# A change to a kernel

A Trainium2 kernel in raw Bass. Each change is traced through the code before it is run; then its result is given, and at the end why.

## The inputs

From the reference program:

~~~python
kernel_name = 'mk_xattn_ffn_d2_seqx_r8_913b9a'
~~~

The reference program's inputs, by name, type and shape:

~~~text
x: float32 [2, 256, 128]
ctx_1024: float32 [2, 512, 128]
mask_SxS2_ik0: int32 [256, 512]
L0_xattn_w_q: float32 [128, 128]
L0_xattn_b_q: float32 [128]
L0_xattn_w_k: float32 [128, 128]
L0_xattn_b_k: float32 [128]
L0_xattn_w_v: float32 [128, 128]
L0_xattn_b_v: float32 [128]
L0_xattn_w_out: float32 [128, 128]
L0_xattn_b_out: float32 [128]
L0_ffn_gate_w: float32 [16, 128]
L0_ffn_gate_bias: float32 [16]
L0_ffn_w1: float32 [16, 96, 128]
L0_ffn_w2: float32 [16, 128, 96]
L0_ffn_w3: float32 [16, 96, 128]
L0_ffn_ws1: float32 [96, 128]
L0_ffn_ws2: float32 [128, 96]
L0_ffn_ws3: float32 [96, 128]
L1_xattn_Wq: float32 [128, 128]
L1_xattn_bq: float32 [128]
L1_xattn_Wk: float32 [128, 128]
L1_xattn_bk: float32 [128]
L1_xattn_Wv: float32 [128, 128]
L1_xattn_bv: float32 [128]
L1_xattn_Wo: float32 [128, 128]
L1_xattn_bo: float32 [128]
L1_xattn_ln_g: float32 [128]
L1_xattn_ln_b: float32 [128]
L1_ffn_gate_w: float32 [128, 8]
L1_ffn_w1: float32 [8, 128, 256]
L1_ffn_b1: float32 [8, 256]
L1_ffn_ln1_g: float32 [8, 256]
L1_ffn_ln1_b: float32 [8, 256]
L1_ffn_w2: float32 [8, 256, 128]
L1_ffn_b2: float32 [8, 128]
L1_ffn_ln_g: float32 [128]
L1_ffn_ln_b: float32 [128]
~~~

## The kernel

This version passes the check below. Parts that the changes do not touch are left out, as marked.

~~~python
from contextlib import ExitStack
import numpy as np
import concourse.bass as bass
from concourse import mybir
F32, BF16, I32 = mybir.dt.float32, mybir.dt.bfloat16, mybir.dt.int32
ALU = mybir.AluOpType
ACT = mybir.ActivationFunctionType
AX = mybir.AxisListType
B, S, S2, D = 2, 256, 512, 128
H, DK = 16, 8
QT, KT = S // 128, S2 // 128
PARTS = 3
STACK = PARTS * PARTS * DK
PAD_ROW, MAX_ROW = 64, 96
Q_ROWS = (slice(0, 64), slice(64, STACK))
MG = 2
ROWS_K = MAX_ROW + MG * PARTS
# ... lines 18 to 21 left out
HG = 4
NG = H // HG
VW = 32
WIDE = 96
SCALE = float(DK) ** -0.5
EPS = 1e-5
MASKED = -float(2.0 ** 100)
# ... lines 29 to 34 stand in the diff
PV_LAG = LAG + HG
HEADS = B * H
# ... lines 37 to 40 left out
ROW_NAMES = ["bv0", "bo0", "bv1", "bo1", "lnf_g", "lnf_b"]
COL_BK0, COL_BQ0, COL_BK1, COL_BQ1, COL_LNG, COL_LNB, COL_G1 = 0, 1, 2, 3, 4, 5, 6
COL_B1 = COL_G1 + 2 * E1
NCOLS = COL_B1 + 2 * E1
def attention_ffn_kernel(nc, x, ctxT, mask, maskT, attn_w, cols, rows, gate_bias, ties, ident,
                         gate0, gate1, wg0, wu0, wd0, wsd0, select0, wu1, bu1, wd1, bd1, out):
    ctx = ExitStack()
    with ctx:
        def sb(name, shape, dt=F32):
            return ctx.enter_context(nc.sbuf_tensor(name, shape, dt))
        def sem(name):
            return ctx.enter_context(nc.semaphore(name))
        k_bounce = [nc.dram_tensor(f"k_bounce{i}", [PARTS, 128, S2 + APART], BF16, kind="Internal").ap()
                    for i in range(4)]
        q_bounce = [nc.dram_tensor(f"q_bounce{i}", [PARTS, PARTS, 128, S], BF16, kind="Internal").ap()
                    for i in range(4)]
        x_sb = sb("x_sb", [128, B, QT, D])
        ctxT_sb = sb("ctxT_sb", [128, B, S2])
        probs = sb("probs", [128, 2 * HG, KT * S])
        mask_q = probs[:, 0, :].bitcast(I32).rearrange("p (t k) -> p t k", t=QT)
        mask_k = probs[:, 1, :].bitcast(I32).rearrange("p (t q) -> p t q", t=KT)
# ... lines 62 to 64 left out
        aw = sb("aw", [128, 2, 4, 128])
        W_K, W_Q, W_V, W_O = 0, 1, 2, 3
        col = sb("col", [128, NCOLS])
        row = sb("row", [128, len(ROW_NAMES), D])
        gbias = sb("gbias", [128, E0])
        idf = sb("idf", [128, 128])
# ... lines 71 to 84 left out
        bias_k = sb("bias_k", [128, KT, S], BF16)
        minus_half = sb("minus_half", [128, 4])
        zero = sb("zero", [128, 1])
        k_full = [early[:, i * S2:(i + 1) * S2] for i in range(4)]
        k_rest = [early[:, (4 + i) * S2:(5 + i) * S2] for i in range(4)]
        part_cols = PARTS * S2 // 2
        k_part = [early[:, 8 * S2 + i * part_cols:8 * S2 + (i + 1) * part_cols].bitcast(BF16)
                  .rearrange("p (a s) -> p a s", a=PARTS) for i in range(4)]
        q_rest = sb("q_rest", [128, S])
        q_part = [sb(f"q_part{b}", [128, PARTS, S], BF16) for b in range(B)]
        k_stack = sb("k_stack", [ROWS_K, B, H, S2], BF16)
        q_stack = sb("q_stack", [ROWS_K, B, H, S], BF16)
        v_ext = [sb(f"v_ext{l}", [128, B * KT, H * (DK + 1) + VW - DK - 1]) for l in range(2)]
        v_heads = [v[:, :, 0:H * (DK + 1)].rearrange("p t (h c) -> p t h c", h=H) for v in v_ext]
        row_max = sb("row_max", [128, 2, QT, MG])
        max_rest = sb("max_rest", [128, QT, MG])
        max_part = sb("max_part", [128, 2, QT, 128], BF16)
        pick = sb("pick", [ROWS_K, MG])
        signs = sb("signs", [ROWS_K, MG, 2], BF16)
# ... lines 104 to 109 stand in the diff
        attT = [[sb(f"attT{b}", [128, S]) for b in range(B)],
                [shared_area[:, (2 + b) * S:(3 + b) * S] for b in range(B)]]
        res = [[x_sb[:, b] for b in range(B)]] + [
# ... lines 113 to 116 left out
        norm = {n: [sb(f"norm_{n}{b}", [128, QT, D]) for b in range(B)] for n in ("a0", "f0", "f1")}
# ... lines 118 to 122 left out
        xT = {n: [sb(f"xT_{n}{b}", [128, S]) for b in range(B)] for n in ("a0", "f0")}
# ... lines 124 to 158 left out
        bank = ctx.enter_context(nc.psum_tensor("bank", [128, 8, 512], F32))
        MISC, OUT = 7, 6
        ld = {n: sem(f"ld_{n}") for n in ("ctx0", "ctx1", "x", "aw0", "aw1", "col", "row", "ident", "mask_q", "mask_k",
                                          "router", "wg0", "wu0", "wd0", "sel", "wu1", "wu1_last", "bu1", "wd1")}
        consts_ready = sem("consts_ready")
        half_ready = sem("half_ready")
        v_zeroed = [sem(f"v_zeroed{l}") for l in range(2)]
        ones_ready = sem("ones_ready")
        parts_zeroed = sem("parts_zeroed")
        picked = sem("picked")
        signs_ready = sem("signs_ready")
        k_zeroed = [sem(f"k_zeroed{b}") for b in range(B)]
        q_zeroed = [sem(f"q_zeroed{b}") for b in range(B)]
        k_signed = [sem(f"k_signed{b}") for b in range(B)]
        mask_ready = sem("mask_ready")
# ... lines 174 to 177 left out
        k_proj = sem("k_proj")
        k_evacuated = sem("k_evacuated")
        k_rest_ready = [sem(f"k_rest_ready{i}") for i in range(4)]
        k_second = sem("k_second")
        k_parts = [sem(f"k_parts{i}") for i in range(4)]
# ... lines 183 to 187 left out
        q_parts = [sem(f"q_parts{i}") for i in range(4)]
        q_written = [sem(f"q_written{i}") for i in range(4)]
        q_stacked = [sem(f"q_stacked{i}") for i in range(4)]
        v_proj = sem("v_proj")
        v_copied = [sem(f"v_copied{i}") for i in range(2 * B)]
        v_ready = [sem(f"v_ready{i}") for i in range(2 * B)]
        misc_ready = sem("misc_ready")
        misc_free = sem("misc_free")
        for_max = sem("for_max")
        max_done = sem("max_done")
        max_parts = sem("max_parts")
# ... lines 199 to 208 left out
        xT_ready = {n: sem(f"xT_ready_{n}") for n in xT}
# ... lines 210 to 223 left out
        rstd1_ready = sem("rstd1_ready")
        last_first = sem("last_first")
# ... lines 226 to 231 stand in the diff
        gelu_done = sem("gelu_done")
        down1_done = sem("down1_done")
# ... lines 234 to 239 left out
        use = {}
# ... lines 241 to 255 left out
        def _(pe):
            mm = pe.matmul
            def misc(name):
                if use:
                    pe.wait_ge(misc_free, len(use))
                use[name] = len(use) + 1
            def k_projection(i):
# ... lines 263 to 275 stand in the diff
                last.then_inc(v_proj, 1)
            def transpose_tokens(n, b):
                if n == "a0":
                    pe.wait_ge(ld["ident"], 16)
                pe.wait_ge(normed[n], QT * (b + 1))
                misc(f"xT_{n}{b}")
                for t in range(QT):
                    last = pe.transpose(bank[:, MISC, t * 128:(t + 1) * 128], norm[n][b][:, t, :], idf[:, :])
                last.then_inc(misc_ready, 1)
            def q_projection(l, b):
                n = ("a0", "a1n")[l]
                pe.wait_ge(xT_ready[n], b + 1)
                misc(f"q{l}{b}")
# ... lines 289 to 297 stand in the diff
                    pe.wait_ge(k_stacked[0], 16 * PARTS)
                    pe.wait_ge(q_stacked[0], 16 * len(Q_ROWS))
                if l == 1 and h == 0 and qt == 0:
                    pe.wait_ge(k_stacked[B + b], 16 * PARTS)
                    pe.wait_ge(heads_stacked[b], 16 * len(Q_ROWS))
                if l == 1 and h == HG and qt == 0:
                    pe.wait_ge(q_stacked[B + b], 16 * len(Q_ROWS))
                if n == H and qt == 0:
                    pe.wait_ge(k_stacked[1], 16 * PARTS)
# ... lines 307 to 309 left out
                if n >= 1:
                    pe.wait_ge(max_done, 2 * (n - 1) + qt + 1)
                mm(bank[:, qt, :], q_stack[0:STACK, b, h, qt * 128:(qt + 1) * 128],
                   k_stack[0:STACK, b, h, :], start=True, stop=True).then_inc(for_max, 1)
            def keep_busy(at, count):
                for _ in range(count):
                    mm(bank[:, at, :], idb[:, :], k_part[0][:, 0, :], start=True, stop=True)
# ... lines 317 to 319 left out
            def max_transpose(g):
                pe.wait_ge(max_parts, g + 1)
                if g == 0:
                    pe.wait_ge(consts_ready, 1)
                misc(f"max{g}")
                o = bank[:, MISC, 0:S // 2].bitcast(BF16)
                for t in range(QT):
                    last = pe.transpose(o[:, t * 128:(t + 1) * 128], max_part[:, g % 2, t, :], idb[:, :])
                last.then_inc(misc_ready, 1)
            def score_cols(n, kts):
                l, b, h = n // HEADS, n % HEADS // H, n % H
                if kts[0] == 0:
# ... lines 332 to 344 stand in the diff
                        pe.wait_ge(hid0_ready, B * PAIRS0)
                    if n >= 2:
                        pe.wait_ge(exp_done, n - 1)
                at = 2 + 2 * (n % 2)
                if l == 0:
                    mm(bank[:, at + kts[0] // 2, :], idb[:, :],
                       bias_k[:, kts[0]:kts[0] + 2, :].rearrange("p t q -> p (t q)"), start=True, stop=False)
                for kt in kts:
                    o = bank[:, at + kt // 2, kt % 2 * S:(kt % 2 + 1) * S]
                    last = mm(o, k_stack[:, b, h, kt * 128:(kt + 1) * 128], q_stack[:, b, h, :],
# ... lines 355 to 357 left out
            def values(g, kt):
                l, b = g // (B * NG), g % (B * NG) // NG
                if kt == 0:
                    pe.wait_ge(exp_done, HG * (g + 1))
# ... lines 362 to 368 stand in the diff
                        pe.wait_ge(res_ready[2], QT * B)
                for j in range(HG):
                    h = g % NG * HG + j
                    last = mm(bank[VW * j:VW * (j + 1), OUT, 0:S], v_ext[l][:, b * KT + kt, h * (DK + 1):h * (DK + 1) + VW],
                              probs[:, (g * HG + j) % (2 * HG), kt * S:(kt + 1) * S],
# ... lines 374 to 376 left out
            def o_transpose(g):
# ... lines 378 to 381 left out
                last.then_inc(misc_ready, 1)
            def att_transpose(l, b):
# ... lines 384 to 387 left out
                last.then_inc(misc_ready, 1)
# ... lines 389 to 533 left out
            def attention(l, extra):
                for s in range(HEADS + PV_LAG):
                    n, columns = l * HEADS + s, s in head_of_step[l]
# ... lines 537 to 558 stand in the diff
                        o_transpose(l * B * NG + group_of(s, OUT_TURN_STEP[l]))
                    first = (s - PV_LAG) % HG
                    for kt in ((first,) if l == 1 else (first, first + 1) if first % 2 == 0 else ()):
                        if s >= PV_LAG:
                            values(l * B * NG + (s - PV_LAG) // HG, kt)
                    for at, f in extra:
# ... lines 565 to 585 stand in the diff
                (33, lambda: gate_logits(0, 0)),
                (36, lambda: up0(0, SHARED)),
# ... lines 588 to 688 left out
        def _(dve):
            steps = [0]
            def then(ins):
                steps[0] += 1
                ins.then_inc(dve_step, 1)
                dve.wait_ge(dve_step, steps[0])
# ... lines 695 to 697 left out
            tt, ts, copy = dve.tensor_tensor, dve.tensor_scalar, dve.tensor_copy
# ... lines 699 to 703 left out
            def normalise(n, b, src):
                dve.wait_ge(rstd_ready[n], b + 1)
                for t in range(QT):
                    ins = ts(norm[n][b][:, t, :], src[:, t, :], mean_var[n, b][:, t, 0:1], rstd[n, b][:, t:t + 1],
                             ALU.subtract, ALU.mult)
                    if n in normed:
                        ins.then_inc(normed[n], 1)
                    else:
                        (then if t == QT - 1 else noted)(ins)
            def xT_copy(n, b):
                dve.wait_ge(misc_ready, use[f"xT_{n}{b}"])
# ... lines 715 to 739 stand in the diff
                if g >= 2 and n % MG == 0 and qt == 0:
                    dve.wait_ge(max_parts, g - 1)
                o = row_max[:, g % 2, qt, n % MG:n % MG + 1]
                if 2 * n + qt >= 2:
                    dve.wait_ge(max_done, 2 * n + qt - 1)
                if n == 0:
                    dve.wait_ge(mask_ready, 1)
                if n < HEADS:
                    ins = dve.tensor_tensor_reduce(discard[:, qt, :], bank[:, qt, :], bias_q[:, qt, :], 1.0, LOWEST,
                                                   ALU.add, ALU.max, o)
                else:
                    ins = dve.tensor_reduce(o, bank[:, qt, :], AX.X, ALU.max)
                ins.then_inc(max_done, 1)
            def divide(g):
                l, b = g // (B * NG), g % (B * NG) // NG
                dve.wait_ge(misc_ready, use[f"o{g}"])
                src = bank[:, MISC, 0:S].rearrange("p (t j v) -> p t j v", t=QT, j=HG)
# ... lines 757 to 759 left out
                dve.sem_inc(att_done, 1)
# ... lines 761 to 842 left out
            def gate_shift1(b):
                dve.wait_ge(misc_ready, use[f"gate1{b}"])
                src = bank[:, MISC, 0:QT * E1].rearrange("p (t e) -> p t e", t=QT)
# ... lines 846 to 924 left out
            def accumulate1(b, i):
# ... lines 926 to 930 left out
                for e in range(2):
# ... lines 932 to 938 left out
                    for t in range(QT):
                        at = (e * QT + t) * D
                        dve.scalar_tensor_tensor(out=acc[b][:, t, :], in0=bank[:, at_bank, at:at + D],
                                                 scalar=combine[1][b][:, t, 2 * i + e:2 * i + e + 1], in1=acc[b][:, t, :],
                                                 op0=ALU.mult, op1=ALU.add).then_inc(acc_done, 1)
# ... lines 944 to 946 left out
            def finish(b):
# ... lines 948 to 956 left out
                for t in range(QT):
                    dve.scalar_tensor_tensor(out=result[:, b, t, :], in0=o[:, t, :], scalar=rstd["out", b][:, t:t + 1],
                                             in1=res_bias[3][b][:, t, :], op0=ALU.mult, op1=ALU.add).then_inc(stored_ready, 1)
            def attention(l, extra):
                for s in range(HEADS + PV_LAG):
# ... lines 962 to 973 stand in the diff
                            f()
            def first_k_rest():
                dve.wait_ge(ld["col"], 16)
                dve.wait_ge(k_evacuated, 1)
                dve.scalar_tensor_tensor(out=k_rest[0][:, :], in0=bank[:, 0, :], scalar=col[:, COL_BK0:COL_BK0 + 1],
                                         in1=k_part[0][:, 0, :], op0=ALU.add, op1=ALU.subtract).then_inc(k_rest_ready[0], 1)
            def first_k_third():
                dve.wait_ge(k_second, 1)
                tt(k_part[0][:, 2, :], k_rest[0][:, :], k_part[0][:, 1, :], ALU.subtract).then_inc(k_parts[0], 1)
            def first_q_split():
                bias = col[:, COL_BQ0:COL_BQ0 + 1]
                dve.wait_ge(misc_ready, use["q00"])
                then(ts(q_part[0][:, 0, :], bank[:, MISC, 0:S], bias, None, ALU.add))
                dve.sem_inc(q_early, 1)
                then(dve.scalar_tensor_tensor(out=q_rest[:, :], in0=bank[:, MISC, 0:S], scalar=bias,
                                              in1=q_part[0][:, 0, :], op0=ALU.add, op1=ALU.subtract))
                dve.sem_inc(misc_free, 1)
                first_k_third()
                then(copy(q_part[0][:, 1, :], q_rest[:, :]))
                dve.sem_inc(q_early, 1)
                tt(q_part[0][:, 2, :], q_rest[:, :], q_part[0][:, 1, :], ALU.subtract).then_inc(q_parts[0], 1)
            dve.memset(k_stack[PAD_ROW:MAX_ROW, 0].bitcast(F32), 0.0).then_inc(k_zeroed[0], 1)
            dve.wait_ge(ld["x"], 16)
            norm_stats("a0", 0, x_sb[:, 0])
            dve.wait_ge(var_ready["a0"], QT)
            norm_stats("a0", 1, x_sb[:, 1])
            dve.wait_ge(ld["ident"], 16)
            own = idf[MAX_ROW:ROWS_K, MAX_ROW:ROWS_K].rearrange("p (j a) -> p j a", j=MG)
            dve.tensor_reduce(pick[MAX_ROW:ROWS_K, :], own, AX.X, ALU.add).then_inc(picked, 1)
            normalise("a0", 0, x_sb[:, 0])
            dve.wait_ge(picked, 1)
            ts(signs[MAX_ROW:ROWS_K, :, :], pick[MAX_ROW:ROWS_K, :].unsqueeze(2).to_broadcast([ROWS_K - MAX_ROW, MG, 2]),
# ... lines 1006 to 1021 stand in the diff
                (31.5, lambda: xT_copy("f0", 0)),
# ... lines 1023 to 1048 left out
            stats0(0)
            c_copy(0, 1)
# ... lines 1051 to 1058 stand in the diff
            head_max(HEADS + 0, 0)
            head_max(HEADS + 0, 1)
            head_max(HEADS + 1, 0)
            head_max(HEADS + 1, 1)
            hidden0(1, 5)
            head_max(HEADS + 2, 0)
            head_max(HEADS + 2, 1)
            attention(1, [
# ... lines 1067 to 1074 stand in the diff
                (31.5, lambda: xT_copy("f1", 0)),
                (33.5, lambda: gate_shift1(0)),
# ... lines 1077 to 1115 left out
            finish(1)
        @block.scalar
# ... lines 1118 to 1127 stand in the diff
            act.dma_start(aw[:, 0], attn_w[:, 0]).then_inc(ld["aw0"], 16)
            act.dma_start(col[:, :], cols).then_inc(ld["col"], 16)
            act.dma_start(aw[:, 1], attn_w[:, 1]).then_inc(ld["aw1"], 16)
# ... lines 1131 to 1134 left out
            act.copy(k_stack[PAD_ROW:MAX_ROW, 1].bitcast(F32),
                     zero[PAD_ROW:MAX_ROW, :].unsqueeze(2).to_broadcast([MAX_ROW - PAD_ROW, H, S2 // 2])).then_inc(k_zeroed[1], 1)
            act.wait_ge(ld["col"], 16)
            def v_copy(i, at):
                l, b = divmod(i, B)
                act.wait_ge(v_proj, i + 1)
# ... lines 1141 to 1162 stand in the diff
                pair = signs[MAX_ROW:ROWS_K, :, :].rearrange("p j c -> p (j c)").bitcast(F32)
                act.copy(k_stack[MAX_ROW:ROWS_K, b, half * n:(half + 1) * n].rearrange("p (g j) s -> p g (j s)", j=MG).bitcast(F32)
# ... lines 1165 to 1172 stand in the diff
                act.copy(sel[0:PARTS * E0, :, :], sel_f[:, :, :]).then_inc(sel_ready, 1)
            def max_copy(g):
                b, h = g % (HEADS // MG) // (H // MG), g % (H // MG) * MG
                act.wait_ge(misc_ready, use[f"max{g}"])
                act.copy(q_stack[MAX_ROW:ROWS_K, b, h:h + MG, :],
                         bank[MAX_ROW:ROWS_K, MISC, 0:S // 2].bitcast(BF16).unsqueeze(1)
                         .to_broadcast([ROWS_K - MAX_ROW, MG, S])).then_inc(max_copied, 1)
                act.wait_ge(max_copied, g + 1)
                act.sem_inc(misc_free, 1)
            def exponentials(n):
                g = n // HG
                if n == 0:
                    act.wait_ge(mask_ready, 2)
# ... lines 1186 to 1196 left out
            def gate_exponential(l, b):
                e, src = (E0, bank[:, MISC, 0:QT * E0].rearrange("p (t e) -> p t e", t=QT)) if l == 0 else \
# ... lines 1199 to 1234 left out
            def normalise1(b, i):
# ... lines 1236 to 1241 left out
                for e in range(2):
                    for t in (0, 1) if w in BOTH_ON_ACT else (1,):
                        k = 2 * t + e
                        act.activation(hn1[:, w % 2, t, e, :], bank[:, 2 * (w % 2) + t, e * H1:(e + 1) * H1], ACT.Identity,
                                       bias=shift1[:, w % 2, k:k + 1], scale=rs1[:, w % 2, k:k + 1]).then_inc(norm1_done[t], 1)
            def query_tokens(b):
                act.wait_ge(misc_ready, use[f"xT_a1n{b}"])
                act.activation(xT["a1n"][b][:, :], bank[:, MISC, 0:S], ACT.Identity, bias=col[:, COL_LNB:COL_LNB + 1],
# ... lines 1250 to 1263 stand in the diff
                act.wait_ge(xT_ready["f1"], B)
                act.sem_inc(misc_free, 1)
            def with_one(b):
                act.wait_ge(xT_ready["f1"], b + 1)
                act.wait_ge(ones_ready, B)
                act.copy(xT_one[b][0:REST, :], xT["f1"][b][0:REST, :]).then_inc(xT_one_ready, 1)
            def gelu1(b, i):
# ... lines 1271 to 1273 left out
                for e in range(2):
                    for half in range(2):
                        k = 2 * e + half
                        c = 2 * (2 * i + e) + half
                        act.wait_ge(tr1_ready, 4 * w + 2 * e + 2)
                        act.activation(hid1[:, w % 2, k, :], bank[:, 4 + e, half * S:(half + 1) * S], ACT.Gelu,
# ... lines 1280 to 1287 stand in the diff
            ])
            for i in range(4):
# ... lines 1290 to 1299 left out
            silu(0, 5)
            silu(1, SHARED)
# ... lines 1302 to 1309 stand in the diff
            silu(1, 5)
            load_table(3, ACT.Exp)
# ... lines 1312 to 1319 stand in the diff
                (39, lambda: gelu1(0, 0)),
            ])
# ... lines 1322 to 1340 left out
        def _(pool):
            steps = [0]
            def then(ins):
                steps[0] += 1
                ins.then_inc(pool_step, 1)
                pool.wait_ge(pool_step, steps[0])
# ... lines 1347 to 1353 left out
            def add_row(s, b, name):
# ... lines 1355 to 1362 left out
                pool.tensor_tensor(res_bias[s][b][:, :, :], res[s][b], r, ALU.add).then_inc(res_bias_ready[s], 1)
# ... lines 1364 to 1366 left out
            def q_zero(b):
                pool.memset(q_stack[PAD_ROW:MAX_ROW, b].bitcast(F32), 0.0).then_inc(q_zeroed[b], 1)
                pool.wait_ge(q_zeroed[b], 1)
            pool.wait_ge(half_ready, 2)
            pool.wait_ge(parts_zeroed, 1)
            q_zero(0)
            root("a0", 0)
            pool.wait_ge(rstd_ready["a0"], 1)
            root("a0", 1)
            pool.wait_ge(ld["ident"], 16)
            pool.tensor_copy(idb[:, :], idf[:, :]).then_inc(consts_ready, 1)
            for b in range(B):
                pool.memset(xT_one[b][:, :], 1.0).then_inc(ones_ready, 1)
            for l in range(2):
                pool.memset(v_ext[l][:, :, H * (DK + 1):], 0.0).then_inc(v_zeroed[l], 1)
                pool.memset(v_heads[l][:, :, :, DK], 1.0).then_inc(v_zeroed[l], 1)
            def v_bias(i):
                l, b = divmod(i, B)
                pool.wait_ge(v_copied[i], 1)
                pool.wait_ge(ld["row"], 16)
                v = v_heads[l][:, b * KT:(b + 1) * KT, :, 0:DK]
                bias = row[:, ROW_NAMES.index(f"bv{l}"), :].rearrange("p (h d) -> p h d", h=H)
                pool.tensor_tensor(v, v, bias.unsqueeze(1).to_broadcast([128, KT, H, DK]), ALU.add)\
                    .then_inc(v_ready[i], 1)
            def max_split(g):
                pool.wait_ge(max_done, 2 * MG * (g + 1))
                if g >= 2:
                    pool.wait_ge(misc_ready, use[f"max{g - 2}"])
                m = row_max[:, g % 2, :, :]
                own = max_part[:, g % 2, :, MAX_ROW:ROWS_K].rearrange("p t (j a) -> p t j a", j=MG)
                part = [own[:, :, :, a] for a in range(PARTS)]
# ... lines 1398 to 1401 left out
            def k_split(i, part):
                if part == 0:
                    pool.wait_ge(k_evacuated, i + 1)
                    pool.tensor_tensor(k_rest[i][:, :], k_full[i][:, :], k_part[i][:, 0, :], ALU.subtract)\
                        .then_inc(k_rest_ready[i], 1)
                elif part == 1:
                    pool.wait_ge(k_rest_ready[i], 1)
                    then(pool.tensor_copy(k_part[i][:, 1, :], k_rest[i][:, :]))
                else:
                    pool.tensor_tensor(k_part[i][:, 2, :], k_rest[i][:, :], k_part[i][:, 1, :], ALU.subtract)\
                        .then_inc(k_parts[i], 1)
# ... lines 1413 to 1423 left out
            def maxima(groups, extra):
                for g in groups:
                    max_split(g)
# ... lines 1427 to 1439 stand in the diff
                (6, lambda: add_row(0, 0, "bo0")),
                (7, lambda: v_bias(2)),
# ... lines 1442 to 1483 left out
        def _(sp):
            sp.dma_start(ctxT_sb[:, 0], ctxT[:, 0]).then_inc(ld["ctx0"], 16)
            sp.dma_start(x_sb[:, :, :, :], x.rearrange("b (t p) d -> p b t d", p=128)).then_inc(ld["x"], 16)
            sp.dma_start(idf[:, :], ident).then_inc(ld["ident"], 16)
            sp.dma_start(ctxT_sb[:, 1], ctxT[:, 1]).then_inc(ld["ctx1"], 16)
            sp.dma_start(mask_q[:, :, :], mask.rearrange("(t p) k -> p t k", p=128)).then_inc(ld["mask_q"], 16)
            sp.dma_start(mask_k[:, :, :], maskT.rearrange("(t p) q -> p t q", p=128)).then_inc(ld["mask_k"], 16)
            def k_out(i):
                sp.wait_ge(k_parts[i], 1)
                sp.dma_start(k_bounce[i][:, :, 0:S2].rearrange("a p s -> p a s"), k_part[i][:, :, :]).then_inc(k_written[i], 16)
            def k_in(i, heads, signal):
                sp.wait_ge(k_written[i], 16)
                sp.wait_ge(k_zeroed[i % B], 1)
# ... lines 1497 to 1507 stand in the diff
                for rows in Q_ROWS:
                    sp.dma_start(q_stack[rows, i % B, heads, :],
                                 q_bounce[i].rearrange("i j (d h) s -> (i j d) h s", h=H)[rows, heads, :]).then_inc(signal, 16)
            def first_q_out(parts):
                for i in parts:
                    if i < PARTS - 1:
                        sp.wait_ge(q_early, i + 1)
                    else:
# ... lines 1516 to 1526 stand in the diff
            first_q_out((1, 2))
            k_in(0, slice(0, HG), first_stacked)
            q_in(0, slice(0, HG), first_stacked)
            k_in(0, slice(HG, 2 * HG), second_stacked)
            q_in(0, slice(HG, 2 * HG), second_stacked)
# ... lines 1532 to 1538 stand in the diff
            sp.dma_start(g0_sb[:, :], gate0).then_inc(ld["router"], 16)
            sp.dma_start(g1_sb[:, :], gate1).then_inc(ld["router"], 16)
            sp.dma_start(gbias[:, :], gate_bias.to_broadcast([128, E0])).then_inc(ld["router"], 16)
# ... lines 1542 to 1547 left out
            k_out(2)
            k_out(3)
# ... lines 1550 to 1563 stand in the diff
            sp.dma_start(wu1_sb[REST:D, :, :].rearrange("p e n -> p (e n)"),
                         bu1.rearrange("(o p) c -> o (p c)", o=1)).then_inc(ld["bu1"], 16)
# ... lines 1566 to 1569 left out
def kernel(**inputs):
# ... lines 1571 to 1583 left out
    rows = np.stack([a[n] for n in ("L0_xattn_b_v", "L0_xattn_b_out", "L1_xattn_bv", "L1_xattn_bo",
# ... lines 1585 to 1619 left out
~~~

## The check

Each version is built for the chip and then run in the instruction-level simulator with its race detector on. The run must end, and the outputs must be finite and agree with the reference within bounds. A version can fail by a data race, a semaphore race, a deadlock, NaN or inf, wrong values, a read of memory that it has not written, or a refusal by the build. The simulator fills memory that was never written with NaN and refuses most reads of bytes that still belong to an earlier tile. The race detector takes semaphore waits and drains, with what follows from them, as order. Queue order serves between TensorE's matmuls and transposes, except in the row-tile case below; on another engine it does not order a compute instruction's write after an earlier compute instruction's read, whatever the distance. It also counts as data races, when nothing orders them, two engines on one PSUM bank and 32-partition quadrant, reads included; two matmuls from different row tiles of one tiling mode into one bank and quadrant; and two Pool instructions in which different Q7 cores both read or both write the same 16 partitions, the cores being counted from each operand's start partition. A wait on an engine's compute instruction covers its earlier compute instructions. Most reads of SBUF or PSUM bytes last written under another tensor's name are refused, padding included.

## Change 1, to the kernel above

~~~diff
--- before.py
+++ after.py
@@ -29,6 +29,7 @@
 LOWEST = -3.0e38
 NOWHERE, TAKEN = 3.3e38, 3.2e38
 APART = 32
+K_BANK = (0, 2, 3, 7)
 LAG = 5
 BEGUN = 3
 FIRST_LAGS = (3, 3, 4, 4)
@@ -104,6 +105,9 @@
         table = sb("table", [128, 8])
         discard = sb("discard", [128, QT, S2], BF16)
         o_sb = sb("o_sb", [128, 2, S])
+        q_direct = o_sb[:, 0, :]
+        k_direct = k_full[0]
+        bias_direct = sb("bias_direct", [128, 2])
         rden = sb("rden", [128, QT, HG])
         att = [[sb(f"att{b}", [128, QT, D]) for b in range(B)],
                [shared_area[:, b * S:(b + 1) * S].rearrange("p (t d) -> p t d", t=QT) for b in range(B)]]
@@ -226,6 +230,9 @@
         q_first = sem("q_first")
         q_rest_ready = sem("q_rest_ready")
         q_second = sem("q_second")
+        direct_made = sem("direct_made")
+        direct_bias = sem("direct_bias")
+        direct_ready = sem("direct_ready")
         norm1_done = [sem(f"norm1_done{t}") for t in range(QT)]
         q_early = sem("q_early")
         tr1_ready = sem("tr1_ready")
@@ -263,13 +270,40 @@
                 l, b = divmod(i, B)
                 pe.wait_ge(ld[f"ctx{b}"], 16)
                 pe.wait_ge(ld[f"aw{l}"], 16)
-                mm(bank[:, i, :], aw[:, l, W_K, :], ctxT_sb[:, b, :], start=True, stop=True).then_inc(k_proj, 1)
+                if i == 3:
+                    misc("k3")
+                mm(bank[:, K_BANK[i], :], aw[:, l, W_K, :], ctxT_sb[:, b, :], start=True, stop=True)\
+                    .then_inc(misc_ready if i == 3 else k_proj, 1)
+            def by_head(w):
+                return w.rearrange("p (d i j) -> p j i d", d=DK, j=HG)
+            def direct_k():
+                mm(bank[:, 1, :], by_head(aw[:, 0, W_K, :]), ctxT_sb[:, 0, :], start=True, stop=True).then_inc(direct_made, 1)
+            def direct_biases():
+                pe.wait_ge(ld["ident"], 16)
+                pe.wait_ge(ld["col"], 16)
+                mm(bank[:, 5, 0:2], by_head(idf[:, :]), col[:, COL_BK0:COL_BQ0 + 1], start=True, stop=True).then_inc(direct_made, 1)
+            def direct_q():
+                pe.wait_ge(xT_ready["a0"], 1)
+                mm(bank[:, OUT, 0:S], by_head(aw[:, 0, W_Q, :]), xT["a0"][0][:, :], start=True, stop=True).then_inc(direct_made, 1)
+            def direct_rows(n, qt):
+                if n == 0:
+                    pe.wait_ge(direct_ready, 2)
+                    pe.wait_ge(k_rest_ready[0], 1)
+                else:
+                    pe.wait_ge(max_done, 2 * (n - 1) + qt + 1)
+                rows = slice(n * 32, n * 32 + DK)
+                mm(bank[:, qt, :], q_direct[rows, qt * 128:(qt + 1) * 128], k_direct[rows, :], start=True, stop=True)\
+                    .then_inc(for_max, 1)
             def v_projection(i, at):
                 l, b = divmod(i, B)
                 pe.wait_ge(ld[f"ctx{b}"], 16)
                 pe.wait_ge(ld[f"aw{l}"], 16)
-                if at == 3:
-                    pe.wait_ge(k_evacuated, 4)
+                if i == 1:
+                    pe.wait_ge(direct_ready, 2)
+                if i == 2:
+                    pe.wait_ge(direct_bias, 1)
+                if i == 3:
+                    pe.wait_ge(k_evacuated, 2)
                 for t in range(KT):
                     last = mm(bank[:, at, t * D:(t + 1) * D], ctxT_sb[:, b, t * 128:(t + 1) * 128],
                               aw[:, l, W_V, :], start=True, stop=True)
@@ -289,9 +323,8 @@
                 mm(bank[:, MISC, 0:S], aw[:, l, W_Q, :], xT[n][b][:, :], start=True, stop=True).then_inc(misc_ready, 1)
             def score_rows(n, qt):
                 l, b, h = n // HEADS, n % HEADS // H, n % H
-                if n == 0 and qt == 0:
+                if n == BEGUN and qt == 0:
                     pe.wait_ge(first_stacked, 16 * (PARTS + len(Q_ROWS)))
-                    pe.wait_ge(k_evacuated, 2)
                 if n == HG and qt == 0:
                     pe.wait_ge(second_stacked, 16 * (PARTS + len(Q_ROWS)))
                 if n == 2 * HG and qt == 0:
@@ -332,13 +365,15 @@
                     if n % MG == 0:
                         pe.wait_ge(max_copied, n // MG + 1)
                     if n == 0:
-                        pe.wait_ge(k_signed[0], 2)
-                        pe.wait_ge(k_evacuated, 4)
+                        pe.wait_ge(k_signed[0], 1)
+                        pe.wait_ge(k_evacuated, 3)
                         pe.wait_ge(mask_ready, 2)
                         pe.wait_ge(v_copied[3], 1)
                     if n == 1:
                         pe.wait_ge(v_copied[0], 1)
-                        pe.wait_ge(v_copied[1], 1)
+                        pe.wait_ge(v_copied[2], 1)
+                    if n == H // 2:
+                        pe.wait_ge(k_signed[0], 2)
                     if n == H:
                         pe.wait_ge(k_signed[1], 2)
                     if n == HEADS:
@@ -362,7 +397,7 @@
                     if g % NG == 0:
                         pe.wait_ge(v_ready[g // NG], 1)
                     if g == 0:
-                        pe.wait_ge(v_copied[2], 1)
+                        pe.wait_ge(v_copied[1], 1)
                     if g >= 1:
                         pe.wait_ge(o_copied, g)
                     if g == B * NG:
@@ -537,22 +572,18 @@
                     m = l * HEADS + head_of_step[l].get(s, 0)
                     transposes = s % MG == 1 and 0 <= (s - 3) // MG < HEADS // MG
                     at_once = columns and m == n - MG - 1
-                    rows = l * BEGUN <= s < HEADS
+                    rows = BEGUN <= s < HEADS
                     if rows:
                         score_rows(n, 0)
-                    if l == 0 and s < FIRST_LAGS[0]:
-                        keep_busy(5, 2)
                     if transposes and at_once:
                         max_transpose(l * HEADS // MG + (s - 3) // MG)
                         score_rows(n, 1)
-                        keep_busy(5, 2 if s == FIRST_LAGS[0] else 0)
+                        keep_busy(5, 2 if l == 1 and s == FIRST_LAGS[0] else 0)
                     if columns:
                         score_cols(m, range(0, KT // 2))
                         score_cols(m, range(KT // 2, KT))
                     if rows and not (transposes and at_once):
                         score_rows(n, 1)
-                    if l == 0 and s < FIRST_LAGS[0]:
-                        keep_busy(5, 2)
                     if transposes and not at_once:
                         max_transpose(l * HEADS // MG + (s - 3) // MG)
                     if group_of(s, OUT_TURN_STEP[l]) in range(B * NG - 1):
@@ -565,21 +596,28 @@
                         if at == s:
                             f()
             k_projection(0)
+            direct_k()
             v_projection(0, 4)
+            direct_biases()
             transpose_tokens("a0", 0)
             q_projection(0, 0)
+            direct_q()
             k_projection(1)
+            direct_rows(0, 0)
             k_projection(2)
-            k_projection(3)
-            transpose_tokens("a0", 1)
-            v_projection(1, 5)
-            q_projection(0, 1)
-            v_projection(2, OUT)
-            v_projection(3, 3)
+            direct_rows(0, 1)
+            v_projection(1, OUT)
+            direct_rows(1, 0)
+            v_projection(2, 5)
+            direct_rows(1, 1)
+            v_projection(3, 2)
+            direct_rows(2, 0)
+            direct_rows(2, 1)
             pe.wait_ge(consts_ready, 1)
-            pe.wait_ge(v_copied[1], 1)
-            keep_busy(5, 5)
             attention(0, [
+                (4, lambda: transpose_tokens("a0", 1)),
+                (6, lambda: q_projection(0, 1)),
+                (10, lambda: k_projection(3)),
                 (27, lambda: att_transpose(0, 0)),
                 (29, lambda: out_projection(0, 0)),
                 (31, lambda: transpose_tokens("f0", 0)),
@@ -715,25 +753,17 @@
                 then(copy(xT[n][b][:, :], bank[:, MISC, 0:S]))
                 dve.sem_inc(xT_ready[n], 1)
                 dve.sem_inc(misc_free, 1)
-            def q_split(l, b):
-                i = l * B + b
-                c = COL_BQ0
-                dve.wait_ge(misc_ready, use[f"q{l}{b}"])
-                then(ts(q_part[b][:, 0, :], bank[:, MISC, 0:S], col[:, c:c + 1], None, ALU.add))
-                then(dve.scalar_tensor_tensor(out=q_rest[:, :], in0=bank[:, MISC, 0:S], scalar=col[:, c:c + 1],
-                                              in1=q_part[b][:, 0, :], op0=ALU.add, op1=ALU.subtract))
+            def q_remainder(i):
+                l, b = divmod(i, B)
+                c = (COL_BQ0, COL_BQ1)[l]
+                dve.wait_ge(q_first, i)
+                dve.scalar_tensor_tensor(out=q_rest[:, :], in0=bank[:, MISC, 0:S], scalar=col[:, c:c + 1],
+                                         in1=q_part[b][:, 0, :], op0=ALU.add, op1=ALU.subtract).then_inc(q_rest_ready, 1)
+                dve.wait_ge(q_rest_ready, i)
                 dve.sem_inc(misc_free, 1)
-                then(copy(q_part[b][:, 1, :], q_rest[:, :]))
-                tt(q_part[b][:, 2, :], q_rest[:, :], q_part[b][:, 1, :], ALU.subtract).then_inc(q_parts[i], 1)
-            def q_remainder(b):
-                dve.wait_ge(q_first, b + 1)
-                dve.scalar_tensor_tensor(out=q_rest[:, :], in0=bank[:, MISC, 0:S], scalar=col[:, COL_BQ1:COL_BQ1 + 1],
-                                         in1=q_part[b][:, 0, :], op0=ALU.add, op1=ALU.subtract).then_inc(q_rest_ready, 1)
-                dve.wait_ge(q_rest_ready, b + 1)
-                dve.sem_inc(misc_free, 1)
-            def q_third(b):
-                dve.wait_ge(q_second, b + 1)
-                tt(q_part[b][:, 2, :], q_rest[:, :], q_part[b][:, 1, :], ALU.subtract).then_inc(q_parts[B + b], 1)
+            def q_third(i):
+                dve.wait_ge(q_second, i)
+                tt(q_part[i % B][:, 2, :], q_rest[:, :], q_part[i % B][:, 1, :], ALU.subtract).then_inc(q_parts[i], 1)
             def head_max(n, qt):
                 dve.wait_ge(for_max, 2 * n + qt + 1)
                 g = n // MG
@@ -962,12 +992,12 @@
                     n = l * HEADS + s
                     if group_of(s - 1, OUT_TURN_STEP[l]) in range(B * NG - 1):
                         divide(l * B * NG + group_of(s - 1, OUT_TURN_STEP[l]))
-                    if l * BEGUN <= s < HEADS:
+                    if BEGUN <= s < HEADS:
                         head_max(n, 0)
                     for at, f in extra:
                         if at == s - 0.5:
                             f()
-                    if l * BEGUN <= s < HEADS:
+                    if BEGUN <= s < HEADS:
                         head_max(n, 1)
                     for at, f in extra:
                         if at == s:
@@ -1006,16 +1036,20 @@
                -1.0, None, ALU.mult).then_inc(signs_ready, 1)
             first_k_rest()
             first_q_split()
-            normalise("a0", 1, x_sb[:, 1])
-            xT_copy("a0", 1)
             dve.wait_ge(ld["mask_q"], 16)
             ts(bias_q[:, :, :], mask_q[:, :, :], 0.0, MASKED, ALU.is_equal, ALU.mult).then_inc(mask_ready, 1)
-            q_split(0, 1)
-            def column_bias():
-                dve.wait_ge(ld["mask_k"], 16)
-                ts(bias_k[:, :, :], mask_k[:, :, :], 0.0, MASKED, ALU.is_equal, ALU.mult).then_inc(mask_ready, 1)
+            head_max(0, 0)
+            head_max(0, 1)
+            head_max(1, 0)
+            head_max(1, 1)
+            dve.wait_ge(ld["mask_k"], 16)
+            ts(bias_k[:, :, :], mask_k[:, :, :], 0.0, MASKED, ALU.is_equal, ALU.mult).then_inc(mask_ready, 1)
+            head_max(2, 0)
+            head_max(2, 1)
             attention(0, [
-                (2, lambda: column_bias()),
+                (3, lambda: normalise("a0", 1, x_sb[:, 1])),
+                (6.5, lambda: q_remainder(1)),
+                (7.5, lambda: q_third(1)),
                 (27.5, lambda: attT_copy(0, 0)),
                 (29.5, lambda: add_attention(0, 0)),
                 (30.5, lambda: normalise("f0", 0, res[1][0])),
@@ -1051,8 +1085,8 @@
             hidden0(1, 0)
             normalise("a1n", 0, res[2][0])
             hidden0(1, 1)
-            q_remainder(0)
-            q_third(0)
+            q_remainder(2)
+            q_third(2)
             hidden0(1, 2)
             hidden0(1, 3)
             hidden0(1, 4)
@@ -1067,8 +1101,8 @@
                 (3, lambda: add_experts0(1)),
                 (5.5, lambda: stats0(1)),
                 (7, lambda: normalise("a1n", 1, res[2][1])),
-                (9.5, lambda: q_remainder(1)),
-                (10.5, lambda: q_third(1)),
+                (9.5, lambda: q_remainder(3)),
+                (10.5, lambda: q_third(3)),
                 (27.5, lambda: attT_copy(1, 0)),
                 (29.5, lambda: add_attention(1, 0)),
                 (30.5, lambda: normalise("f1", 0, res[3][0])),
@@ -1118,10 +1152,25 @@
         def _(act):
             def k_evacuate(i):
                 c = (COL_BK0, COL_BK1)[i // B]
-                act.wait_ge(k_proj, i + 1)
+                if i == 3:
+                    act.wait_ge(misc_ready, use["k3"])
+                else:
+                    act.wait_ge(k_proj, i + 1)
+                src = bank[:, K_BANK[i], :]
                 if i >= 1:
-                    act.activation(k_full[i][:, :], bank[:, i, :], ACT.Identity, bias=col[:, c:c + 1])
-                act.activation(k_part[i][:, 0, :], bank[:, i, :], ACT.Identity, bias=col[:, c:c + 1]).then_inc(k_evacuated, 1)
+                    act.activation(k_full[i][:, :], src, ACT.Identity, bias=col[:, c:c + 1])
+                act.activation(k_part[i][:, 0, :], src, ACT.Identity, bias=col[:, c:c + 1]).then_inc(k_evacuated, 1)
+                if i == 3:
+                    act.wait_ge(k_evacuated, 4)
+                    act.sem_inc(misc_free, 1)
+            def direct_k():
+                act.wait_ge(direct_made, 2)
+                act.copy(bias_direct[:, :], bank[:, 5, 0:2]).then_inc(direct_bias, 1)
+                act.wait_ge(direct_bias, 1)
+                act.activation(k_direct[:, :], bank[:, 1, :], ACT.Identity, bias=bias_direct[:, 0:1]).then_inc(direct_ready, 1)
+            def direct_q():
+                act.wait_ge(direct_made, 3)
+                act.activation(q_direct[:, :], bank[:, OUT, 0:S], ACT.Identity, bias=bias_direct[:, 1:2]).then_inc(direct_ready, 1)
             def k_second_part(i):
                 act.wait_ge(k_rest_ready[i], 1)
                 act.copy(k_part[i][:, 1, :], k_rest[i][:, :]).then_inc(k_second, 1)
@@ -1141,22 +1190,23 @@
                 act.wait_ge(v_zeroed[l], 2)
                 act.copy(v_heads[l][:, b * KT:(b + 1) * KT, :, 0:DK],
                          bank[:, at, :].rearrange("p (t h d) -> p t h d", t=KT, h=H)).then_inc(v_copied[i], 1)
-            def first_xT_copy():
-                act.wait_ge(misc_ready, use["xT_a00"])
-                act.copy(xT["a0"][0][:, :], bank[:, MISC, 0:S]).then_inc(xT_ready["a0"], 1)
-                act.wait_ge(xT_ready["a0"], 1)
+            def tokens_copy(b):
+                act.wait_ge(misc_ready, use[f"xT_a0{b}"])
+                act.copy(xT["a0"][b][:, :], bank[:, MISC, 0:S]).then_inc(xT_ready["a0"], 1)
+                act.wait_ge(xT_ready["a0"], b + 1)
                 act.sem_inc(misc_free, 1)
             k_evacuate(0)
-            first_xT_copy()
+            direct_k()
+            tokens_copy(0)
             act.dma_start(row[:, :, :], rows.to_broadcast([128, len(ROW_NAMES), D])).then_inc(ld["row"], 16)
             k_second_part(0)
+            direct_q()
             k_evacuate(1)
             v_copy(0, 4)
             k_evacuate(2)
-            k_evacuate(3)
-            v_copy(1, 5)
-            v_copy(2, OUT)
-            v_copy(3, 3)
+            v_copy(1, OUT)
+            v_copy(2, 5)
+            v_copy(3, 2)
             def k_sign(b, half):
                 n = H // 2
                 act.wait_ge(signs_ready, 1)
@@ -1165,8 +1215,6 @@
                          .rearrange("p g (j s) -> p g j s", j=MG),
                          pair.unsqueeze(1).unsqueeze(3).to_broadcast([ROWS_K - MAX_ROW, n // MG, MG, S2 // 2]))\
                     .then_inc(k_signed[b], 1)
-            k_sign(0, 0)
-            k_sign(0, 1)
             def sel_cast():
                 act.wait_ge(ld["sel"], 16)
                 act.wait_ge(pads_zeroed, 3 + B)
@@ -1250,14 +1298,17 @@
                                scale=col[:, COL_LNG:COL_LNG + 1]).then_inc(xT_ready["a1n"], 1)
                 act.wait_ge(xT_ready["a1n"], b + 1)
                 act.sem_inc(misc_free, 1)
-            def q_first_part(b):
-                act.wait_ge(q_written[b], 16 * PARTS)
-                act.wait_ge(misc_ready, use[f"q1{b}"])
-                act.activation(q_part[b][:, 0, :], bank[:, MISC, 0:S], ACT.Identity, bias=col[:, COL_BQ1:COL_BQ1 + 1])\
+            def q_first_part(i):
+                l, b = divmod(i, B)
+                c = (COL_BQ0, COL_BQ1)[l]
+                if l == 1:
+                    act.wait_ge(q_written[b], 16 * PARTS)
+                act.wait_ge(misc_ready, use[f"q{l}{b}"])
+                act.activation(q_part[b][:, 0, :], bank[:, MISC, 0:S], ACT.Identity, bias=col[:, c:c + 1])\
                     .then_inc(q_first, 1)
-            def q_second_part(b):
-                act.wait_ge(q_rest_ready, b + 1)
-                act.copy(q_part[b][:, 1, :], q_rest[:, :]).then_inc(q_second, 1)
+            def q_second_part(i):
+                act.wait_ge(q_rest_ready, i)
+                act.copy(q_part[i % B][:, 1, :], q_rest[:, :]).then_inc(q_second, 1)
             def last_tokens():
                 act.wait_ge(misc_ready, use["xT_f11"])
                 act.copy(xT["f1"][1][:, :], bank[:, MISC, 0:S]).then_inc(xT_ready["f1"], 1)
@@ -1280,8 +1331,13 @@
                                        bias=col[:, COL_B1 + c:COL_B1 + c + 1],
                                        scale=col[:, COL_G1 + c:COL_G1 + c + 1]).then_inc(gelu_done, 1)
             attention(0, [
-                (5, lambda: k_sign(1, 0)),
-                (8, lambda: k_sign(1, 1)),
+                (4, lambda: tokens_copy(1)),
+                (6, lambda: q_first_part(1)),
+                (7, lambda: q_second_part(1)),
+                (8, lambda: k_sign(0, 1)),
+                (10, lambda: k_evacuate(3)),
+                (12, lambda: k_sign(1, 0)),
+                (14, lambda: k_sign(1, 1)),
                 (24, lambda: sel_cast()),
                 (33, lambda: gate_exponential(0, 0)),
                 (37, lambda: load_table(1, ACT.Silu)),
@@ -1302,8 +1358,8 @@
             silu(1, 0)
             silu(1, 1)
             query_tokens(0)
-            q_first_part(0)
-            q_second_part(0)
+            q_first_part(2)
+            q_second_part(2)
             silu(1, 2)
             silu(1, 3)
             silu(1, 4)
@@ -1312,8 +1368,8 @@
             attention(1, [
                 (36, lambda: load_table(4, ACT.Gelu)),
                 (8, lambda: query_tokens(1)),
-                (9, lambda: q_first_part(1)),
-                (10, lambda: q_second_part(1)),
+                (9, lambda: q_first_part(3)),
+                (10, lambda: q_second_part(3)),
                 (33, lambda: with_one(0)),
                 (34, lambda: gate_exponential(1, 0)),
                 (37, lambda: normalise1(0, 0)),
@@ -1427,13 +1483,21 @@
                     for at, f in extra:
                         if at == g:
                             f()
+            def first_k_sign():
+                n = H // 2
+                pool.wait_ge(signs_ready, 1)
+                pair = signs[MAX_ROW:ROWS_K, :, :].rearrange("p j c -> p (j c)").bitcast(F32)
+                pool.tensor_copy(k_stack[MAX_ROW:ROWS_K, 0, 0:n].rearrange("p (g j) s -> p g (j s)", j=MG).bitcast(F32)
+                                 .rearrange("p g (j s) -> p g j s", j=MG),
+                                 pair.unsqueeze(1).unsqueeze(3).to_broadcast([ROWS_K - MAX_ROW, n // MG, MG, S2 // 2]))\
+                    .then_inc(k_signed[0], 1)
+            first_k_sign()
             pool.wait_ge(q_parts[0], 1)
             k_split(1, 0)
             k_split(1, 1)
             k_split(1, 2)
-            pool.wait_ge(k_parts[1], 1)
-            q_zero(1)
             maxima(range(0, HEADS // MG), [
+                (0, lambda: q_zero(1)),
                 (2, lambda: v_bias(0)),
                 (4, lambda: v_bias(1)),
                 (5, lambda: zero_pads()),
@@ -1497,11 +1561,6 @@
                 for a in range(PARTS):
                     sp.dma_start(k_stack[a * PARTS * DK:(a + 1) * PARTS * DK, i % B, heads, :],
                                  k_bounce[i][:, :, 0:S2].rearrange("j (d h) s -> (j d) h s", h=H)[:, heads, :]).then_inc(signal, 16)
-            def q_out(i):
-                sp.wait_ge(q_parts[i], 1)
-                for a in range(PARTS):
-                    sp.dma_start(q_bounce[i][:, a].rearrange("a p s -> p a s"), q_part[i % B][:, :, :])\
-                        .then_inc(q_written[i], 16)
             def q_in(i, heads, signal):
                 sp.wait_ge(q_written[i], 16 * PARTS)
                 sp.wait_ge(q_zeroed[i % B], 1)
@@ -1516,11 +1575,11 @@
                         sp.wait_ge(q_parts[0], 1)
                     sp.dma_start(q_bounce[0][i].rearrange("a p s -> p a s"),
                                  q_part[0][:, i, :].unsqueeze(1).to_broadcast([128, PARTS, S])).then_inc(q_written[0], 16)
-            def later_q_out(b):
-                for part, (written, count) in enumerate(((q_first, b + 1), (q_second, b + 1), (q_parts[B + b], 1))):
+            def later_q_out(i):
+                for part, (written, count) in enumerate(((q_first, i), (q_second, i), (q_parts[i], 1))):
                     sp.wait_ge(written, count)
-                    sp.dma_start(q_bounce[B + b][part].rearrange("a p s -> p a s"),
-                                 q_part[b][:, part, :].unsqueeze(1).to_broadcast([128, PARTS, S])).then_inc(q_written[B + b], 16)
+                    sp.dma_start(q_bounce[i][part].rearrange("a p s -> p a s"),
+                                 q_part[i % B][:, part, :].unsqueeze(1).to_broadcast([128, PARTS, S])).then_inc(q_written[i], 16)
             every = slice(0, H)
             first_q_out((0,))
             k_out(0)
@@ -1532,7 +1591,7 @@
             k_in(0, slice(2 * HG, H), k_stacked[0])
             q_in(0, slice(2 * HG, H), q_stacked[0])
             k_out(1)
-            q_out(1)
+            later_q_out(1)
             k_in(1, every, k_stacked[1])
             q_in(1, every, q_stacked[1])
             sp.dma_start(sel_f[:, :, :], select0).then_inc(ld["sel"], 16)
@@ -1550,14 +1609,14 @@
             sp.wait_ge(scores_ready, HEADS)
             for i in range(B, 2 * B):
                 k_in(i, every, k_stacked[i])
-            later_q_out(0)
+            later_q_out(2)
             q_in(2, slice(0, HG), heads_stacked[0])
             q_in(2, slice(HG, H), q_stacked[2])
             sp.wait_ge(down0_done, 2 * PAIRS0)
             sp.dma_start(wu1_sb[:, :, :], wu1).then_inc(ld["wu1"], 16)
             sp.dma_start(wu1_last[:, :, :], wu1[REST:D].to_broadcast([D, E1, H1])).then_inc(ld["wu1_last"], 16)
             sp.dma_start(wd1_sb[:, :, :], wd1.rearrange("(t p) d -> p t d", p=128)).then_inc(ld["wd1"], 16)
-            later_q_out(1)
+            later_q_out(3)
             q_in(3, slice(0, HG), heads_stacked[1])
             q_in(3, slice(HG, H), q_stacked[3])
             sp.wait_ge(ld["wu1"], 16)
~~~

### Trace

1. The diff in order.
- `K_BANK = (0, 2, 3, 7)`; new aliases `q_direct` (o_sb[:,0]) and `k_direct` (k_full[0]); new SBUF `bias_direct` (8 bytes per partition); three semaphores.
- PE: `k_projection(3)` goes through MISC; `direct_k` uses bank 1, `direct_biases` bank 5, `direct_q` bank 6, `direct_rows` banks 0 and 1; v_projection gets new banks and waits.
- score_rows and score_cols: waits changed; rows start at `BEGUN` in both layers; some keep_busy calls removed; three extras move into attention(0).
- DVE: q_split removed, `q_remainder(i)` and `q_third(i)` generalised; six head_max calls come before attention(0).
- ACT: direct copies, `tokens_copy(b)`, q parts by i, k_sign rescheduled.
- Pool: `first_k_sign` added, `pool.wait_ge(k_parts[1], 1)` removed, `q_zero(1)` moved to group 0's extra.
- SP: q_out(1) becomes later_q_out(1).

2. Does the permutation pick the right heads? Column index is d*16 + i*4 + j, so head h = 4i + j. The output position is 32j + 8i + d. Head n in 0..2 has i=0, j=n and sits at partitions 32n..32n+7, which is `slice(n * 32, n * 32 + DK)`. The starts 0, 32 and 64 are legal row tiles. The biases take the same permutation through `by_head(idf)` and columns 0 and 1 (BK0, BQ0). The values agree.

3. Is bank reuse ordered?
- Bank 0: the readers are ACT k_evacuate(0), covered by direct_ready 2, and DVE first_k_rest, covered by `k_rest_ready[0]`.
- Bank 1: ACT's k_direct read is covered by direct_ready 2.
- Bank 6: v(1) waits direct_ready 2. Bank 5: v(2) waits direct_bias 1. Bank 2: v(3) waits k_evacuated 2, that is k1.
- score_cols(0) uses banks 2 and 3: v_copied[3] and k_evacuated 3. score_cols(1) uses 4 and 5: v_copied[0] and v_copied[2]. OUT waits v_copied[1].
Every bank has its reader covered. Row tiles 0, 32 and 64 also write banks 0 and 1 in turn, and `max_done 2 * (n - 1) + qt + 1` gives 1 and 2 for n=1, 3 and 4 for n=2, so each write waits for the preceding bank read.

4. Direct operands: ACT does direct_bias, waits for it, writes k_direct, then q_direct; PE waits for both through direct_ready 2. bias_direct is filled before use. The next o_sb write follows PE's values, hence PE's direct reads. Later writers of `early` are in lines left out.

5. First stacked heads: at s=3 `score_rows(3, 0)` waits first_stacked, so score_cols(0) afterwards has heads 0..3 loaded. Dropping that wait for n=0..2 is harmless because they do not read the stacks.

6. Does MISC stall? The uses are xT_a00, q00, max0 (s=3), xT_a01 (s=4), max1 (s=5), q01 (s=6), max2 (s=7), max3 (s=9), k3 (s=10). Each has one misc_free: tokens_copy, first_q_split, max_copy, q_remainder, k_evacuate(3). At s=7 DVE runs head_max(7,0), then q_remainder(1), then head_max(7,1). PE issues score_rows(7,0) before its transpose, so no cycle appears whichever side the second row matmul takes. normalise("a0", 1) at DVE step 3 precedes PE's step 4 transpose.

7. q_rest is rewritten by q_remainder(1) after first_q_split's last subtraction read it. q_remainder waits q_first 1, which follows PE's q01, which follows first_stacked, which follows q_parts[0]. That covers the old read. q_first, q_rest_ready and q_second count 1, 2, 3 for i=1, 2, 3. The DRAM layout of later_q_out(1), `q_bounce[1][part]` for all second indices, equals what q_out wrote.

8. k_signed[0] now has a Pool increment and an ACT one. Can ACT's meet the wait for 1? ACT's comes at step 8, after max_copy work which depends on max_parts, and Pool issues max_split after first_k_sign; PE's n=0 wait was passed long before. The head 8 wait asks for 2. This is ordered in count.

9. Pool neighbours. `first_k_sign` runs
`pool.tensor_copy(k_stack[MAX_ROW:ROWS_K, 0, 0:n]...)`, partitions 96..101. Counted from the operand's start partition, core 0 writes them and core 0 reads `signs` there. The last shown Pool instruction before it is `pool.memset(v_heads[l][:, :, :, DK], 1.0)`, start 0, where core 6 writes 96..111. Between them stands only `pool.wait_ge(signs_ready, 1)`, a DVE increment whose chain does not include v_zeroed. Lines 1413 to 1423 are left out there, so the following side is examined too.

10. After first_k_sign comes `pool.wait_ge(q_parts[0], 1)`, then k_split(1, 0), which waits `k_evacuated` 2 and performs `pool.tensor_tensor(k_rest[1]...)` on 128 partitions from 0. Core 6 reads and writes partitions 96..111. Is there a wait on first_k_sign's completion? Its only increment is k_signed[0], and the first waiter is PE at score_cols(0). q_parts[0] comes from DVE after first_q_split, which waits on ACT and PE work that does not need k_signed. k_evacuated 2 is ACT after direct_q, likewise. So core 0 (sign copy of 8*512/2 = 2048 words) and core 6 (k_split) both write partitions 96..101 unordered. The Trainium skill's GPSIMD Engine Reference says consecutive Pool instructions are not a barrier between Q7 cores: each core starts the next instruction once its own share is done. The check counts this as a data race even with different bytes.

11. q_zero(1) has a like fault. It writes partitions 64..95 with cores 0 and 1. Formerly `pool.wait_ge(k_parts[1], 1)` stood before it, covering k_split's full-width write, and q_zero ends in its own q_zeroed wait. Now it follows max_split(0), whose last lines are left out; whether they wait is not shown, so this one stays possible only.

12. Weighing: banks, counts, MISC turns and the permutation hold. The Pool pair first_k_sign then k_split(1, 0) has no ordering path on any schedule and comes early, ahead of anything numerical. The forecast is a data race reported between two Pool instructions on partitions 96..101.

Verdict before the run: it fails with a data race (chance of passing: 14 in 100).

### Result

The version was refused by the build.

~~~text
AssertionError: matmul: the stationary operand (lhsT) lowers to [[1024, 128], [1, 4], [4, 4], [16, 8]], which must be a [K, M] pattern with exactly one free dimension (got 4 dims including the partition dim); slice or rearrange lhsT so its free dims merge (the compiler back end: "RHS AP can only have one free dimension")
  line 1676, in kernel: attention_ffn_kernel(nc, *args)
  line 262, in attention_ffn_kernel: @block.tensor
  line 599, in _: direct_k()
  line 280, in direct_k: mm(bank[:, 1, :], by_head(aw[:, 0, W_K, :]), ctxT_sb[:, 0, :], start=True, stop=True).then_inc(direct_made, 1)
~~~

## Trying a fix

The message says that `direct_k()` hands `mm` a stationary operand with three free dims, `[1, 4], [4, 4], [16, 8]`, after the partition dim `[1024, 128]`, where exactly one is allowed. `by_head`, added by the change, makes them: column d*16 + i*4 + j is walked j, i, d, and steps 1, 4, 16 cannot merge. `direct_biases` and `direct_q` use it too. Only heads 0 to 2 are needed, and one head is a single free dim, step 16, count `DK`. A repair must put each head at partition 32n by its own matmul, and ACT must then read only those eight written partitions. This needs no new tile, unlike permuted weight copies. The Pool orderings of steps 9 to 11 also need waits: two certain, the one before `q_zero(1)` likely, since the end of `max_split` is left out.

~~~diff
--- before.py
+++ after.py
@@ -275,15 +275,18 @@
                 mm(bank[:, K_BANK[i], :], aw[:, l, W_K, :], ctxT_sb[:, b, :], start=True, stop=True)\
                     .then_inc(misc_ready if i == 3 else k_proj, 1)
-            def by_head(w):
-                return w.rearrange("p (d i j) -> p j i d", d=DK, j=HG)
+            def by_head(at, width, w, moving):
+                heads = w.rearrange("p (d h) -> p h d", h=H)
+                for n in range(BEGUN):
+                    last = mm(bank[n * 32:n * 32 + DK, at, 0:width], heads[:, n, :], moving, start=True, stop=True)
+                last.then_inc(direct_made, 1)
             def direct_k():
-                mm(bank[:, 1, :], by_head(aw[:, 0, W_K, :]), ctxT_sb[:, 0, :], start=True, stop=True).then_inc(direct_made, 1)
+                by_head(1, S2, aw[:, 0, W_K, :], ctxT_sb[:, 0, :])
             def direct_biases():
                 pe.wait_ge(ld["ident"], 16)
                 pe.wait_ge(ld["col"], 16)
-                mm(bank[:, 5, 0:2], by_head(idf[:, :]), col[:, COL_BK0:COL_BQ0 + 1], start=True, stop=True).then_inc(direct_made, 1)
+                by_head(5, 2, idf[:, :], col[:, COL_BK0:COL_BQ0 + 1])
             def direct_q():
                 pe.wait_ge(xT_ready["a0"], 1)
-                mm(bank[:, OUT, 0:S], by_head(aw[:, 0, W_Q, :]), xT["a0"][0][:, :], start=True, stop=True).then_inc(direct_made, 1)
+                by_head(OUT, S, aw[:, 0, W_Q, :], xT["a0"][0][:, :])
             def direct_rows(n, qt):
                 if n == 0:
@@ -1166,10 +1169,18 @@
             def direct_k():
                 act.wait_ge(direct_made, 2)
-                act.copy(bias_direct[:, :], bank[:, 5, 0:2]).then_inc(direct_bias, 1)
+                spans = [slice(n * 32, n * 32 + DK) for n in range(BEGUN)]
+                for r in spans:
+                    last = act.copy(bias_direct[r, :], bank[r, 5, 0:2])
+                last.then_inc(direct_bias, 1)
                 act.wait_ge(direct_bias, 1)
-                act.activation(k_direct[:, :], bank[:, 1, :], ACT.Identity, bias=bias_direct[:, 0:1]).then_inc(direct_ready, 1)
+                for r in spans:
+                    last = act.activation(k_direct[r, :], bank[r, 1, :], ACT.Identity, bias=bias_direct[r, 0:1])
+                last.then_inc(direct_ready, 1)
             def direct_q():
                 act.wait_ge(direct_made, 3)
-                act.activation(q_direct[:, :], bank[:, OUT, 0:S], ACT.Identity, bias=bias_direct[:, 1:2]).then_inc(direct_ready, 1)
+                for n in range(BEGUN):
+                    r = slice(n * 32, n * 32 + DK)
+                    last = act.activation(q_direct[r, :], bank[r, OUT, 0:S], ACT.Identity, bias=bias_direct[r, 1:2])
+                last.then_inc(direct_ready, 1)
             def k_second_part(i):
                 act.wait_ge(k_rest_ready[i], 1)
@@ -1492,5 +1503,7 @@
                                  pair.unsqueeze(1).unsqueeze(3).to_broadcast([ROWS_K - MAX_ROW, n // MG, MG, S2 // 2]))\
                     .then_inc(k_signed[0], 1)
+            pool.wait_ge(v_zeroed[1], 2)
             first_k_sign()
+            pool.wait_ge(k_signed[0], 1)
             pool.wait_ge(q_parts[0], 1)
             k_split(1, 0)
@@ -1498,5 +1511,5 @@
             k_split(1, 2)
             maxima(range(0, HEADS // MG), [
-                (0, lambda: q_zero(1)),
+                (0, lambda: (pool.wait_ge(max_parts, 1), q_zero(1))),
                 (2, lambda: v_bias(0)),
                 (4, lambda: v_bias(1)),
~~~

Each stationary operand becomes [128, 8] with one free dim, and matmuls, copies and `direct_rows` agree on partitions 32n to 32n+7. One increment on the last of each three keeps the counts 1, 2, 3 and 2. The Pool waits look back only to Pool work, so they add no cycle. Risks remain: matmuls of `direct_rows` from different row tiles share `for_max`, later writers of `early` are left out, and the head matmuls are narrow. Passing is about even. Chance of passing: 50 in 100.

The patched version passed the check.

The run confirms that the patched version builds and passes; it was not run on a chip. The patch cures the refusal and keeps the direct heads, but replaces each full-width matmul of `by_head` by three narrow ones. The "must" in "A repair must put each head" is too strong: permuted copies of the weights would also give a stationary operand with one free dimension. That such copies need a new tile is not shown either: `o_sb[:, 1, :]` has 256 columns, enough for both weights, though its uses are in lines left out. "two certain" is false: only the wait after `first_k_sign` is certain from the printed lines, since lines 1413 to 1423, left out, may already give the order that the wait before it gives. The need for the wait before `q_zero(1)` also rests on left-out lines, the end of `max_split`. The Pool waits were not tested alone.

## Why change 1 failed

The deciding rule comes from the message: a stationary operand must be a [K, M] pattern with exactly one free dimension. The neighbouring dimensions here, each of more than one element, merge only where the outer step equals the inner step times the inner count, and neither pair in `by_head` satisfies that. Before the change no printed matmul took a rearranged stationary operand. The K and Q projections passed plain slices of `aw`, such as `aw[:, l, W_K, :]`, whose columns are one contiguous run.

On a chip. The build refuses this version, so no program exists and nothing reaches a chip.

The trace in hindsight. Step 2 went wrong. It checked the column order of `by_head` and the row-tile starts and closed with "The values agree", but never wrote out the operand's steps and counts. Whether a stationary operand may have that form was not asked.

The finding of step 10, `first_k_sign` followed by `k_split(1, 0)`, was never reached by the checker, so no run shows it as a race. The same holds for the suspicions of step 9 about the preceding memsets and of step 11 about `q_zero(1)`. The patched version puts a wait at each of the three places, and no run tried it without them, so its pass neither confirms nor refutes any of them.

Step 12 took the permutation as sound and forecast a race, which only a run can report, without weighing a refusal by the build, which comes before any run.

To carry over. When a change gives a matmul a new stationary operand, write out its step and count pairs and check that the free dimensions merge into one, before checking the values it selects.
